# A change to a kernel

A Trainium2 kernel in raw Bass. Each change is traced through the code before it is run; then its result is given, and at the end why.

## The inputs

From the reference program:

~~~python
kernel_name = 'mk_cond_resid_d1_seqx_r2_0a40cd'
_drawn_inputs = setup_inputs
def setup_inputs(seed: int=0):
    np.random.seed(seed)
    _w = jnp.asarray
    def _rec_inputs():
        import jax
        import jax.numpy as jnp
        _rk = jax.random.key(seed)
        x = -0.000125 + 0.9999 * jax.random.normal(jax.random.fold_in(_rk, 1), (8, 512, 512), jnp.float32)
        _lenS = 512 - jax.random.randint(jax.random.fold_in(_rk, 7), (8,), 0, max(1, 512 // 4) + 1, jnp.int32)
        _lenS2 = 512 - jax.random.randint(jax.random.fold_in(_rk, 8), (8,), 0, max(1, 512 // 4) + 1, jnp.int32)
        cond_1024 = -0.00493535 + 1.00056 * jax.random.normal(jax.random.fold_in(_rk, 11), (8, 512), jnp.float32)
        return (x, cond_1024)
    x, cond_1024 = _rec_inputs()
    def _L0_cond_setup():
        import jax, jax.numpy as jnp
        import numpy as np
        INPUT_DIM = 512
        LATENT_DIM = 512
        key = jax.random.key(seed)
        ks = jax.random.split(key, 8)
        B, T = (64, 256)
        concat_dim = INPUT_DIM + LATENT_DIM
        s = lambda fan_in: 1.0 / np.sqrt(fan_in)
        return {'x': jax.random.normal(ks[0], (B, T, INPUT_DIM), dtype=jnp.float32), 'h0': jax.random.normal(ks[1], (B, LATENT_DIM), dtype=jnp.float32), 'w_W': jax.random.uniform(ks[2], (concat_dim, 2 * LATENT_DIM), jnp.float32, -s(concat_dim), s(concat_dim)), 'w_b': jax.random.uniform(ks[3], (2 * LATENT_DIM,), jnp.float32, -s(concat_dim), s(concat_dim)), 'wx_W': jax.random.uniform(ks[4], (INPUT_DIM, LATENT_DIM), jnp.float32, -s(INPUT_DIM), s(INPUT_DIM)), 'wx_b': jax.random.uniform(ks[5], (LATENT_DIM,), jnp.float32, -s(INPUT_DIM), s(INPUT_DIM)), 'wh_W': jax.random.uniform(ks[6], (LATENT_DIM, LATENT_DIM), jnp.float32, -s(LATENT_DIM), s(LATENT_DIM)), 'wh_b': jax.random.uniform(ks[7], (LATENT_DIM,), jnp.float32, -s(LATENT_DIM), s(LATENT_DIM))}
    _L0_cond_all = _L0_cond_setup()
    _L0_cond_in = {k: v for k, v in _L0_cond_all.items() if k in ('w_W', 'w_b', 'wx_W', 'wx_b', 'wh_W', 'wh_b')}
    del _L0_cond_all
    return {'x': x, 'cond_1024': cond_1024, 'L0_cond_w_W': _L0_cond_in['w_W'], 'L0_cond_w_b': _L0_cond_in['w_b'], 'L0_cond_wx_W': _L0_cond_in['wx_W'], 'L0_cond_wx_b': _L0_cond_in['wx_b'], 'L0_cond_wh_W': _L0_cond_in['wh_W'], 'L0_cond_wh_b': _L0_cond_in['wh_b']}
def setup_inputs(seed=0):
    import zlib
    import numpy as np
    out = dict(_drawn_inputs(seed))
    spreads = {}
    factors = {'L0_cond_w_b': 25.789, 'L0_cond_wx_b': 2.765, 'L0_cond_wh_b': 5.617}
    for name, (base, spread) in spreads.items():
        noise = np.random.default_rng([zlib.crc32(name.encode()), seed]).standard_normal(out[name].shape)
        drawn = base * np.exp(spread * noise) if base else spread * noise
        out[name] = jnp.asarray(drawn.astype(out[name].dtype))
    for name, factor in factors.items():
        out[name] = (out[name] * factor).astype(out[name].dtype)
    return out
~~~

## The kernel

This version passes the check below.

~~~python
import concourse.bass as bass
from concourse import mybir
from contextlib import ExitStack
F32 = mybir.dt.float32
ALU = mybir.AluOpType
ACT = mybir.ActivationFunctionType
P = 128
Q = 32
def build(nc, x, h0, w_h, w_x, b_x, b_h, out):
    KC, T, B = x.shape[1], x.shape[2], x.shape[3]
    GATES = 3
    R, M, Z = range(GATES)
    HALVES = 2
    HC = KC // HALVES
    HB = HC * B
    STEPS = 16
    BLOCKS = T // STEPS
    TOK = STEPS * B
    UNITS = HALVES * GATES * HC
    Y_HALF = STEPS // 2
    S = STEPS - 1
    TILES = P // Q
    COLS = GATES * P
    X_TILE = 32
    x_list = [(u, k) for u in range(UNITS) for k in range(KC)]
    X_FROM = [-(-len(x_list) * s // (STEPS - 1)) for s in range(STEPS)] + [len(x_list)]
    X_PLAN = [x_list[X_FROM[s]:X_FROM[s + 1]] for s in range(STEPS)]
    X_ENDS = [[u for u, k in plan if k == KC - 1] for plan in X_PLAN]
    RM_A = (0, P, 0)
    RMZ_B = (P, P + P // 2, 1)
    Z_A = (2 * P + P // 2, P // 2, 2)
    GROUP_BANKS = 3
    WX_PARTS = 6
    PAIR = 2
    TRI = 3
    REGION = HB * TRI
    HALF = REGION + 2
    ctx = ExitStack()
    with ctx:
        def sb(name, shape, dt=F32):
            return ctx.enter_context(nc.sbuf_tensor(name, shape, dt))
        def sem(name):
            return ctx.enter_context(nc.semaphore(name))
        def halves(name):
            return [sem(f"{name}{o}") for o in range(HALVES)]
        x_sb = sb("x_sb", [P, KC, T * B])
        x_next = sb("x_next", [P, 2, KC, TOK])
        wx = sb("wx", [P, UNITS, KC, P])
        wh = sb("wh", [P, KC, TILES, COLS])
        bias_x = sb("bias_x", [P, UNITS])
        bias_h = sb("bias_h", [P, KC])
        xg = sb("xg", [P, 2, STEPS, UNITS, B])
        h_0 = sb("h_0", [P, KC, B])
        h = sb("h", [P, STEPS, HALVES, HALF])
        y = sb("y", [P, KC, STEPS, B])
        turned = sb("turned", [P, HALVES, GATES, HC, Q])
        add = sb("add", [P, 2, HALVES, GATES, HB, PAIR])
        pre_r = sb("pre_r", [P, HALVES, HB])
        pre_z = sb("pre_z", [P, HALVES, HB])
        m_by = sb("m_by", [P, HALVES, HB, PAIR])
        m_pre = sb("m_pre", [P, HALVES, HB, PAIR])
        h_by = sb("h_by", [P, HALVES, HB, TRI])
        warm = sb("warm", [P, KC])
        ps = ctx.enter_context(nc.psum_tensor("ps", [P, 8, 512], F32))
        X_BANK = 4
        def h_of(s, k):
            o, ci = divmod(k, HC)
            at = 1 + TRI * B * ci + 1
            return h[:, s, o, at:at + TRI * (B - 1) + 1:TRI]
        def product_of(o, g):
            return turned[:, o, g, :, 0:B]
        def x_of(par, o, g):
            return add[:, par, o, g, :, 1].rearrange("p (c b) -> p c b", b=B)
        bias_loaded = sem("bias_loaded")
        h0_loaded = sem("h0_loaded")
        wh_loaded = sem("wh_loaded")
        wx_loaded = [sem(f"wx_loaded{i}") for i in range(WX_PARTS)]
        x0_loaded = sem("x0_loaded")
        x_loaded = sem("x_loaded")
        y_stored = sem("y_stored")
        start_h = sem("start_h")
        ps_cleared = sem("ps_cleared")
        constants = sem("constants")
        rm_a_done = sem("rm_a_done")
        z_a_done = sem("z_a_done")
        rmz_b_done = sem("rmz_b_done")
        rm_a_turned = sem("rm_a_turned")
        z_a_turned = sem("z_a_turned")
        rm_b_turned = sem("rm_b_turned")
        z_b_turned = sem("z_b_turned")
        x_product = sem("x_product")
        r_summed = halves("r_summed")
        z_summed = halves("z_summed")
        r_ready = halves("r_ready")
        z_ready = halves("z_ready")
        m_pre_ready = halves("m_pre_ready")
        tanh_ready = halves("tanh_ready")
        h_ready = halves("h_ready")
        x_placed = sem("x_placed")
        hm_ready = halves("hm_ready")
        xg_ready = sem("xg_ready")
        xg_turned = sem("xg_turned")
        y_added = sem("y_added")
        y_taken = sem("y_taken")
        block = ctx.enter_context(nc.Block())
        def held(eng, value):
            return value if isinstance(value, int) else eng.snap(value)
        @block.sync
        def _(sp):
            sp.sem_inc(y_stored, 16)
            x_flat = x.rearrange("p c t b -> p c (t b)")
            out_flat = out.rearrange("p c t b -> p c (t b)")
            sp.dma_start(x_next[:, 0], x_flat[:, :, 0:TOK]).then_inc(x0_loaded, 16)
            for i in range(WX_PARTS):
                us = slice(i * UNITS // WX_PARTS, (i + 1) * UNITS // WX_PARTS)
                sp.dma_start(wx[:, us], w_x[:, us]).then_inc(wx_loaded[i], 16)
                if i == 0:
                    sp.dma_start(bias_x[:, :], b_x).then_inc(bias_loaded, 16)
                    sp.dma_start(bias_h[:, :], b_h).then_inc(bias_loaded, 16)
                    sp.dma_start(h_0[:, :, :], h0).then_inc(h0_loaded, 16)
                    sp.dma_start(x_sb[:, :, 0:TOK], x_flat[:, :, 0:TOK]).then_inc(x0_loaded, 16)
            for k in range(KC):
                sp.dma_start(wh[:, k], w_h[:, k]).then_inc(wh_loaded, 16)
            sp.dma_start(x_next[:, 1], x_flat[:, :, TOK:2 * TOK]).then_inc(x_loaded, 16)
            sp.dma_start(x_sb[:, :, TOK:2 * TOK], x_flat[:, :, TOK:2 * TOK]).then_inc(x_loaded, 16)
            def store(i):
                sp.wait_ge(y_added, sp.snap(i * STEPS + 2 * STEPS))
                sp.sem_inc(y_taken, 1)
                sp.dma_start(out_flat[:, :, bass.ds(sp.snap(i * TOK), TOK)],
                             y[:, :, :, :].rearrange("p c t b -> p c (t b)")).then_inc(y_stored, 16)
            with sp.Fori(0, BLOCKS - 2) as i:
                sp.wait_ge(x_loaded, sp.snap(i * 32 + 32))
                sp.wait_ge(x_product, sp.snap(i * UNITS + UNITS))
                cols = bass.ds(sp.snap(i * TOK + 2 * TOK), TOK)
                sp.dma_start(x_next[:, bass.ds(sp.snap(i % 2), 1)].rearrange("p a c t -> p (a c) t"),
                             x_flat[:, :, cols]).then_inc(x_loaded, 16)
                sp.dma_start(x_sb[:, :, cols], x_flat[:, :, cols]).then_inc(x_loaded, 16)
                store(i)
            sp.wait_ge(x_loaded, (BLOCKS - 1) * 32)
            sp.sem_inc(x_loaded, 32)
            with sp.Fori(BLOCKS - 2, BLOCKS) as i:
                store(i)
            sp.wait_ge(y_stored, 16 * (BLOCKS + 1))
        @block.tensor
        def _(pe):
            def x_products(plan, parity, unit0):
                for u, k in plan:
                    if k == 0 and not (isinstance(unit0, int) and unit0 + u < 2):
                        pe.wait_ge(xg_ready, unit0 + (u - 1))
                    if isinstance(unit0, int) and k == 0 and u * WX_PARTS % UNITS == 0:
                        pe.wait_ge(wx_loaded[u * WX_PARTS // UNITS], 16)
                    for j in range(P // X_TILE):
                        at = slice(X_TILE * j, X_TILE * (j + 1))
                        mm = pe.matmul(ps[at, X_BANK + u % 2, 0:TOK], wx[:, u, k, at], x_next[:, parity, k, :],
                                       start=(k == 0), stop=(k == KC - 1), tile_position=(0, X_TILE * j))
                    if k == KC - 1:
                        mm.then_inc(x_product, 1)
            def products(group, half, s):
                at, cols, bank = group
                for k in range(half * HC, (half + 1) * HC):
                    for j in range(TILES):
                        mm = pe.matmul(ps[Q * j:Q * j + B, bank, 0:cols], h_of(s - 1 if s else S, k),
                                       wh[:, k, j, at:at + cols], start=(k == 0), stop=(k == KC - 1),
                                       tile_position=(0, Q * j))
                return mm
            def step(t0, s):
                nxt = held(pe, t0 + (s + 1))
                pe.wait_ge(h_ready[0], nxt)
                products(RM_A, 0, s)
                pe.wait_ge(z_b_turned, nxt)
                products(RMZ_B, 0, s)
                pe.wait_ge(h_ready[1], nxt)
                products(RM_A, 1, s).then_inc(rm_a_done, 1)
                products(Z_A, 0, s)
                products(Z_A, 1, s).then_inc(z_a_done, 1)
                products(RMZ_B, 1, s).then_inc(rmz_b_done, 1)
            pe.wait_ge(x0_loaded, 2 * 16)
            x_products(x_list, 0, 0)
            pe.wait_ge(wh_loaded, KC * 16)
            pe.wait_ge(ps_cleared, 1)
            with nc.Fori(0, BLOCKS // 2, engines=(mybir.EngineType.PE,), hint_back_edge=True) as i:
                for parity in range(2):
                    t0 = pe.snap(i * (2 * STEPS) + parity * STEPS)
                    unit0 = pe.snap(i * (2 * UNITS) + (parity + 1) * UNITS)
                    pe.wait_ge(x_loaded, pe.snap(i * 64 + (parity + 1) * 32))
                    for s in range(STEPS):
                        step(t0, s)
                        x_products(X_PLAN[s], 1 - parity, unit0)
        @block.scalar
        def _(act):
            def empty(u, which, unit0):
                act.wait_ge(bias_loaded, 2 * 16)
                act.wait_ge(x_product, unit0 + (u + 1))
                dst = xg[:, which, :, u, :].rearrange("p a t b -> p (a t) b")
                act.activation(dst, ps[:, X_BANK + u % 2, 0:TOK].rearrange("p (t b) -> p t b", b=B),
                               ACT.Identity, bias=bias_x[:, u:u + 1]).then_inc(xg_ready, 1)
            def place_x(which, s):
                dst = add[:, s % 2].rearrange("p o g i w -> p (o g i) w")[:, :, 1]
                act.activation(dst, xg[:, which, s].rearrange("p a u b -> p (a u b)"), ACT.Copy).then_inc(x_placed, 1)
            def reset(o, nxt):
                act.wait_ge(r_summed[o], nxt)
                act.activation(m_by[:, o, :, 1], pre_r[:, o, :], ACT.Sigmoid).then_inc(r_ready[o], 1)
            def update(o, nxt):
                act.wait_ge(z_summed[o], nxt)
                act.activation(h_by[:, o, :, 2], pre_z[:, o, :], ACT.Sigmoid).then_inc(z_ready[o], 1)
            def new(o, s, nxt):
                act.wait_ge(m_pre_ready[o], nxt)
                n_twice = h[:, s - 1 if s else S, o, 1:1 + REGION].rearrange("p (i w) -> p i w", w=TRI)[:, :, 0::2]
                act.activation(n_twice, m_pre[:, o, :, 1].unsqueeze(2).to_broadcast([P, HB, 2]), ACT.Tanh)\
                    .then_inc(tanh_ready[o], 1)
            def step(t0, s, this, other, unit0):
                nxt = held(act, t0 + (s + 1))
                reset(0, nxt)
                update(0, nxt)
                new(0, s, nxt)
                reset(1, nxt)
                update(1, nxt)
                new(1, s, nxt)
                for u in X_ENDS[s]:
                    empty(u, other, unit0)
                if s < S:
                    place_x(this, s + 1)
                else:
                    act.wait_ge(xg_ready, unit0 + UNITS)
                    act.sem_inc(xg_turned, 1)
                    place_x(other, 0)
            act.wait_ge(bias_loaded, 2 * 16)
            act.activation(warm[:, :], bias_h[:, :], ACT.Sigmoid)
            for u in range(UNITS):
                empty(u, slice(0, 1), 0)
            act.wait_ge(xg_ready, UNITS)
            place_x(slice(0, 1), 0)
            with nc.Fori(0, BLOCKS, engines=(mybir.EngineType.Activation,), hint_back_edge=True) as i:
                t0 = act.snap(i * STEPS)
                this = bass.ds(act.snap(i % 2), 1)
                other = bass.ds(act.snap((i + 1) % 2), 1)
                unit0 = act.snap(i * UNITS + UNITS)
                for s in range(STEPS):
                    step(t0, s, this, other, unit0)
        @block.vector
        def _(dve):
            def turn(bank, at, o, g0, g1):
                cols = (g1 - g0) * HC * Q
                return dve.transpose(turned[:, o, g0:g1].rearrange("p g c q -> p (g c) q"),
                                     ps[:, bank, at:at + cols].rearrange("p (c q) -> p c q", q=Q))
            def sum_r(o, par, nxt):
                dve.tensor_tensor(pre_r[:, o].rearrange("p (c b) -> p c b", b=B), product_of(o, R), x_of(par, o, R),
                                  ALU.add).then_inc(r_summed[o], 1)
            def sum_z(o, par, nxt):
                dve.tensor_tensor(pre_z[:, o].rearrange("p (c b) -> p c b", b=B), product_of(o, Z), x_of(par, o, Z),
                                  ALU.add).then_inc(z_summed[o], 1)
            def mix_m(o, par, nxt):
                dve.wait_ge(r_ready[o], nxt)
                dve.wait_ge(hm_ready[o], nxt)
                dve.tensor_tensor_scan(m_pre[:, o].rearrange("p i w -> p (i w)"),
                                       m_by[:, o].rearrange("p i w -> p (i w)"),
                                       add[:, par, o, M].rearrange("p i w -> p (i w)"), 0.0, ALU.mult, ALU.add)\
                    .then_inc(m_pre_ready[o], 1)
            def mix_h(o, s, nxt):
                dve.wait_ge(tanh_ready[o], nxt)
                dve.wait_ge(z_ready[o], nxt)
                dve.tensor_tensor_scan(h[:, s, o, 0:REGION], h_by[:, o].rearrange("p i w -> p (i w)"),
                                       h[:, s - 1 if s else S, o, 1:1 + REGION], 0.0, ALU.mult, ALU.add)\
                    .then_inc(h_ready[o], 1)
            def step(t0, i, s):
                nxt = held(dve, t0 + (s + 1))
                par = s % 2
                if s % Y_HALF == 0:
                    dve.wait_ge(y_added, held(dve, t0 + (s + Y_HALF)))
                dve.wait_ge(rm_a_done, nxt)
                turn(0, 0, 0, R, Z).then_inc(rm_a_turned, 1)
                dve.wait_ge(rm_a_turned, nxt)
                dve.wait_ge(x_placed, nxt)
                sum_r(0, par, nxt)
                dve.wait_ge(z_a_done, nxt)
                turn(2, 0, 0, Z, GATES).then_inc(z_a_turned, 1)
                dve.wait_ge(z_a_turned, nxt)
                sum_z(0, par, nxt)
                mix_m(0, par, nxt)
                dve.wait_ge(rmz_b_done, nxt)
                turn(1, 0, 1, R, Z).then_inc(rm_b_turned, 1)
                mix_h(0, s, nxt)
                dve.wait_ge(rm_b_turned, nxt)
                sum_r(1, par, nxt)
                turn(1, P, 1, Z, GATES).then_inc(z_b_turned, 1)
                dve.wait_ge(z_b_turned, held(dve, t0 + (s + 2)))
                sum_z(1, par, nxt)
                mix_m(1, par, nxt)
                mix_h(1, s, nxt)
            dve.sem_inc(z_b_turned, 1)
            dve.memset(ps[:, 0:GROUP_BANKS, :], 0.0).then_inc(ps_cleared, 1)
            dve.memset(m_by[:, :, :, :], 0.0).then_inc(constants, 1)
            dve.memset(h_by[:, :, :, :], 0.0).then_inc(constants, 1)
            dve.memset(h[:, :, :, :], 0.0).then_inc(start_h, 1)
            dve.wait_ge(constants, 2)
            dve.memset(h_by[:, :, :, 1], -1.0).then_inc(constants, 1)
            dve.wait_ge(constants, 3)
            dve.wait_ge(ps_cleared, 1)
            dve.wait_ge(h0_loaded, 16)
            dve.wait_ge(start_h, 1)
            for o in range(HALVES):
                for ci in range(HC):
                    start = dve.tensor_copy(h_of(S, HC * o + ci), h_0[:, HC * o + ci, :])
                    start.then_inc(h_ready[o] if ci == HC - 1 else start_h, 1)
            dve.wait_ge(start_h, 1 + HALVES)
            with nc.Fori(0, BLOCKS, engines=(mybir.EngineType.DVE,), hint_back_edge=True) as i:
                t0 = dve.snap(i * STEPS)
                for s in range(STEPS):
                    step(t0, i, s)
        @block.gpsimd
        def _(pool):
            def hidden(o, par, nxt):
                pool.wait_ge(rm_b_turned if o else rm_a_turned, nxt)
                pool.tensor_tensor(add[:, par, o, M, :, 0].rearrange("p (c b) -> p c b", b=B), product_of(o, M),
                                   bias_h[:, HC * o:HC * (o + 1)].unsqueeze(2).to_broadcast([P, HC, B]), ALU.add)\
                    .then_inc(hm_ready[o], 1)
            def add_x(s, t0, nxt, after):
                if s == 0:
                    pool.wait_ge(y_stored, held(pool, t0 + 16))
                pool.wait_ge(h_ready[0], after)
                pool.wait_ge(h_ready[1], after)
                at = s * B
                cols = slice(t0 * B + at, t0 * B + at + B) if isinstance(t0, int) else bass.ds(t0 * B + at, B)
                hs = h[:, s, :, 1:1 + REGION].rearrange("p o (c b w) -> p o c b w", b=B, w=TRI)[:, :, :, :, 1]
                pool.tensor_tensor(y[:, :, s, :].rearrange("p (o c) b -> p o c b", c=HC),
                                   x_sb[:, :, cols].rearrange("p (o c) b -> p o c b", c=HC), hs, ALU.add)\
                    .then_inc(y_added, 1)
            def step(t0, s):
                nxt = held(pool, t0 + (s + 1))
                for o in range(HALVES):
                    hidden(o, s % 2, nxt)
                add_x(s, t0, nxt, held(pool, t0 + (s + 2)))
            pool.sem_inc(y_added, STEPS)
            pool.wait_ge(bias_loaded, 2 * 16)
            pool.wait_ge(x0_loaded, 2 * 16)
            with nc.Fori(0, BLOCKS, engines=(mybir.EngineType.Pool,), hint_back_edge=True) as i:
                t0 = pool.snap(i * STEPS)
                for s in range(STEPS):
                    step(t0, s)
def kernel(x, cond_1024, L0_cond_w_W, L0_cond_w_b, L0_cond_wx_W, L0_cond_wx_b, L0_cond_wh_W, L0_cond_wh_b):
    import numpy as np
    import concourse.bacc as bacc
    from concourse.bass_utils import run_bass_kernel_spmd
    x, cond = np.asarray(x), np.asarray(cond_1024)
    w_W, wx_W, wh_W = np.asarray(L0_cond_w_W), np.asarray(L0_cond_wx_W), np.asarray(L0_cond_wh_W)
    w_b, wx_b, wh_b = np.asarray(L0_cond_w_b), np.asarray(L0_cond_wx_b), np.asarray(L0_cond_wh_b)
    B, T, D = x.shape
    KC = D // P
    J = P // Q
    def by_partition(a, axis):
        a = np.moveaxis(a, axis, 0)
        a = a.reshape(J, KC, Q, *a.shape[1:]).swapaxes(1, 2)
        return a.reshape(P, KC, *a.shape[3:])
    def gates(rz, m):
        return [rz[..., 0:D], m, rz[..., D:2 * D]]
    rows_h = by_partition(np.stack(gates(w_W[D:], wh_W), 1), 0)
    rows_x = by_partition(np.stack(gates(w_W[:D], wx_W), 1), 0)
    to_h = rows_h.reshape(P, KC, 3, J, 2, KC // 2, Q).transpose(0, 1, 3, 2, 4, 5, 6)
    rm_a, rmz_b = to_h[:, :, :, 0:2, 0], to_h[:, :, :, :, 1]
    z_a = to_h[:, :, :, 2, 0]
    h_cols = np.concatenate([a.reshape(P, KC, J, -1) for a in (rm_a, rmz_b, z_a)], 3)
    arrays = {
        "x": np.ascontiguousarray(by_partition(x, 2).transpose(0, 1, 3, 2)),
        "h0": np.ascontiguousarray(by_partition(cond, 1)),
        "w_h": np.ascontiguousarray(h_cols),
        "w_x": np.ascontiguousarray(rows_x.reshape(P, KC, 3, J, 2, KC // 2, Q).transpose(0, 4, 2, 5, 1, 3, 6)
                                    .reshape(P, 3 * KC, KC, P)),
        "b_x": np.ascontiguousarray(by_partition(np.stack(gates(w_b, wx_b), 1), 0).reshape(P, 2, KC // 2, 3)
                                    .transpose(0, 1, 3, 2).reshape(P, 3 * KC)),
        "b_h": np.ascontiguousarray(by_partition(wh_b, 0)),
    }
    nc = bacc.Bacc("TRN2", target_bir_lowering=False, num_devices=1)
    args = {n: nc.dram_tensor(f"in_{n}", a.shape, F32, kind="ExternalInput").ap() for n, a in arrays.items()}
    out = nc.dram_tensor("out_h", (P, KC, T, B), F32, kind="ExternalOutput").ap()
    build(nc, out=out, **args)
    r = run_bass_kernel_spmd(nc, [{f"in_{n}": a for n, a in arrays.items()}], core_ids=[0])
    got = r.results[0]["out_h"]
    got = got.reshape(J, Q, KC, T, B).transpose(4, 3, 0, 2, 1)
    return np.ascontiguousarray(got.reshape(B, T, D))
~~~

## The check

Each version is built for the chip and then run in the instruction-level simulator with its race detector on. The run must end, and the outputs must be finite and agree with the reference within bounds. A version can fail by a data race, a semaphore race, a deadlock, NaN or inf, wrong values, a read of memory that it has not written, or a refusal by the build. The simulator fills memory that was never written with NaN and refuses most reads of bytes that still belong to an earlier tile.

## Change 1, to the kernel above

~~~diff
--- before.py
+++ after.py
@@ -13,7 +13,7 @@
     HALVES = 2
     HC = KC // HALVES
     HB = HC * B
-    STEPS = 16
+    STEPS = 32
     BLOCKS = T // STEPS
     TOK = STEPS * B
     UNITS = HALVES * GATES * HC
~~~

### Trace

1. The diff has one hunk: `STEPS = 16` becomes `STEPS = 32`. With x of (8, 512, 512), B=8, T=512, KC=4, HC=2, HB=16 and UNITS=12 stay. BLOCKS goes 32 to 16, TOK 128 to 256, S 15 to 31, Y_HALF 8 to 16. `X_PLAN`, `x_next`, `xg`, `h`, `y`, PSUM banks 4 and 5, and every semaphore value scaled by `STEPS`, `BLOCKS` or `t0` are touched.

2. Space per partition: x_sb stays 65,536 B, wx and wh 24,576 B each. x_next becomes 2\*4\*256\*4 = 8,192 B, xg 2\*32\*12\*8\*4 = 24,576 B, h 32\*2\*50\*4 = 12,800 B, y 4\*32\*8\*4 = 4,096 B. The small buffers add only a few KiB, so the sum is near 170 KiB, well below the roughly 208 KiB usable that the Trainium skill's SBUF page gives.

3. Does the projection still fit its bank? `ps[at, X_BANK + u % 2, 0:TOK]` is 256 fp32 = 1,024 B. The Trainium skill's PSUM page allows 512 fp32 columns per matmul, in one 2 KiB bank, so this is legal.

4. Does the plan still cover all products? `x_list` has 48 entries and `X_FROM[s]` is ceil(48\*s/31): 0, 2, 4, 5, ..., 47 at s=30, then 48 at s=31 and 48 again. Step 31 has an empty plan. Unit 11 ends at entry 47, in step 30, so ACT empties it before step 31 waits `xg_ready` at `unit0 + UNITS`. PE's wait at `unit0 + (u - 1)` concerns unit u-2, which ended in the same step or an earlier one. No cycle arises here.

5. Input loads: `x_loaded` gains 32 per block from two DMAs of 16, independent of STEPS. PE waits 32 for block 0 and 16\*32 = 512 for block 15. SP supplies 32 + 14\*32 + 32 = 512. These counts agree.

6. Are slots of `h` reused too early? DVE waits `y_added` at `t0 + (s + Y_HALF)`. `pool.sem_inc(y_added, STEPS)` starts it at 32. Block 1, s=0 asks 48, meaning sixteen additions done, slots 0 to 15. At s=16 it asks 64, all of block 0. The protection scales.

7. Is every remaining literal 16 still consistent? In `add_x` stands `if s == 0: pool.wait_ge(y_stored, held(pool, t0 + 16))`, with `t0 = pool.snap(i * STEPS)`. Here 16 is a DMA increment and t0 is serving as 16 per block. `y_stored` starts at 16 by `sp.sem_inc(y_stored, 16)` and each `store(i)` adds 16 through its DMA. Previously block i asked 16\*i + 16, that is i stores complete.

8. By hand under the new value: block 0 asks 16 and passes. Block 1 asks 32 + 16 = 48, but store(0) alone brings the count to 32. A 48 needs store(1) as well. For block 8 it would be 272, sixteen stores, and for block 15 it would be 496, above the final total of 16 + 16\*16 = 272.

9. Can store(1) run before Pool passes? `store(i)` waits `y_added` at `i * STEPS + 2 * STEPS`: 64 for i=0, 96 for i=1. After block 0, y_added is 32 + 32 = 64, so store(0) goes. The next 32 increments come only from `add_x` in block 1, behind the blocked Pool wait. Pool waits on store(1), store(1) waits on Pool: a closed cycle.

10. How far does the rest get? Pool in block 1 step 0 issues both `hidden` instructions, then stands at the wait. DVE finishes step 0, then in step 1 `dve.wait_ge(hm_ready[o], nxt)` asks 34 while `hm_ready` has 33. `m_pre_ready`, the tanh and `h_ready` then stop, and PE and ACT follow. No other increment of `y_stored` exists in the code.

11. Could something fail earlier, in block 0? The `y` buffer is written there for the first time and store(0) reads it after 64 additions. Slot `h_of(S, k)` is now slot 31, filled from `h_0` under the same name, and `place_x` reads an `xg` half filled by the twelve prologue units with `xg_ready` waited at 12. Nothing there fails.

12. Weighing: the `y_stored` count is certain on every schedule and met at the first step of block 1. No possible race or wrong value comes before it. The forecast is a run that stops with all engines waiting.

Verdict before the run: it deadlocks (chance of passing: 2 in 100).

### Result

The version deadlocked.

~~~text
DeadlockException: Deadlock detected!
simulate(): machine quiescent with 46 timeline(s) still parked — deadlock:
  core 0 I-106: parked on SemWait { wait: SyncWait { sync_type: semaphore, id: 142, ant_name: Some("y_added"), wait_mode: sem_ge_reg, wait_value: None, wait_reg: Some("SP_tmp_103") }, receive_overhead_ns: 0 }
  core 0 I-2412: parked on SemWait { wait: SyncWait { sync_type: semaphore, id: 135, ant_name: Some("h_ready0"), wait_mode: sem_ge_reg, wait_value: None, wait_reg: Some("PE_tmp_2409") }, receive_overhead_ns: 29 }
  core 0 I-4290: parked on SemWait { wait: SyncWait { sync_type: semaphore, id: 131, ant_name: Some("m_pre_ready0"), wait_mode: sem_ge_reg, wait_value: None, wait_reg: Some("Activation_tmp_4283") }, receive_overhead_ns: 8 }
[cut]
~~~

## Trying a fix

Steps 7 to 9 found this fault: SP's line parked on `y_added` is the store side of that cycle, while the `h_ready0` and `m_pre_ready0` lines match step 10. Pool's line is likely cut. The wait needs 16 per block, so `i * 16 + 16`.

~~~diff
--- before.py
+++ after.py
@@ -315,7 +315,7 @@
                                    bias_h[:, HC * o:HC * (o + 1)].unsqueeze(2).to_broadcast([P, HC, B]), ALU.add)\
                     .then_inc(hm_ready[o], 1)
-            def add_x(s, t0, nxt, after):
+            def add_x(s, t0, i, after):
                 if s == 0:
-                    pool.wait_ge(y_stored, held(pool, t0 + 16))
+                    pool.wait_ge(y_stored, held(pool, i * 16 + 16))
                 pool.wait_ge(h_ready[0], after)
                 pool.wait_ge(h_ready[1], after)
@@ -326,9 +326,9 @@
                                    x_sb[:, :, cols].rearrange("p (o c) b -> p o c b", c=HC), hs, ALU.add)\
                     .then_inc(y_added, 1)
-            def step(t0, s):
+            def step(t0, i, s):
                 nxt = held(pool, t0 + (s + 1))
                 for o in range(HALVES):
                     hidden(o, s % 2, nxt)
-                add_x(s, t0, nxt, held(pool, t0 + (s + 2)))
+                add_x(s, t0, i, held(pool, t0 + (s + 2)))
             pool.sem_inc(y_added, STEPS)
             pool.wait_ge(bias_loaded, 2 * 16)
@@ -337,5 +337,5 @@
                 t0 = pool.snap(i * STEPS)
                 for s in range(STEPS):
-                    step(t0, s)
+                    step(t0, i, s)
 def kernel(x, cond_1024, L0_cond_w_W, L0_cond_w_b, L0_cond_wx_W, L0_cond_wx_b, L0_cond_wh_W, L0_cond_wh_b):
     import numpy as np
~~~

Block 1 now asks 32, which store(0) supplies, and block 15 asks 256 of a final 272. Each wait still covers the store that last read `y`. The dropped parameter `nxt` had no use in `add_x`. The `x_loaded`, `x_product` and `y_added` counts scale, and space fits. The remaining risk is a fault in the later blocks, which the deadlock kept from running; the counts speak against one. Chance of passing: 92 in 100.

The patched version passed the check.

The pass confirms the recount at `STEPS = 32` in the simulator; the patched version was not run on a chip. The patch cures the fault, adds no more order than needed and gives up nothing of the change. "Each wait still covers the store that last read `y`" is too wide: block 0 asks 16, the preset, with no earlier store. That Pool's line was left out was a guess.

## Why change 1 failed

A threshold has to grow by what its semaphore gains per block. For `y_stored` that is the DMA increment of `store(i)`, whatever `STEPS` is, while `t0` grows by `STEPS`. Before the change the two were equal at 16, so one expression served for both, and Pool overwrote `y` only after the previous block's store.

By the code's arithmetic a chip would hang too, since store(1), which would raise `y_stored` to 48, can never be issued; not run.

The trace in hindsight. The forecast was right, and by the real cause. Steps 7 to 9 decided it, and step 10's chain agrees with the parked waits that the message prints.

Recounted: the `X_FROM` values, 512 for `x_loaded`, 272 against 496 for `y_stored`, 34 against 33 for `hm_ready`, and the listed buffer sizes all hold; the sum in step 2 is nearer 165 KiB than 170. One detail is wrong: step 11 says that store(0) reads `y` after 64 additions, but 32 of the 64 in `y_added` are the preset `pool.sem_inc(y_added, STEPS)`, so it reads after 32 additions, which are all of block 0. The forecast does not depend on it.

The pass of the patched version, which keeps `STEPS = 32`, settles the doubts closed in steps 2 to 6 and 11 as far as the simulator goes.

To carry over. When a loop or block size constant changes, check each semaphore threshold that the constant scales, with or without a bare literal beside it, and recount increments per block against what the wait asks in the second block; a DMA's 16 can coincide with the old constant.
